# A change to a kernel

A Trainium2 kernel in raw Bass. Each change is traced through the code before it is run; then its result is given, and at the end why.

## The inputs

From the reference program:

~~~python
kernel_name = 'mk_seq_postln_d1_jaxref_r4_94fb8f'
~~~

The reference program's inputs, by name, type and shape:

~~~text
L0_attn_x: float32 [4, 1024, 256]
L0_attn_W_attn: float32 [768, 256]
L0_attn_b_attn: float32 [768]
L0_attn_W_proj: float32 [256, 256]
L0_attn_b_proj: float32 [256]
L0_attn_rel_emb: float32 [32, 16]
L0_ffn_gate_w: float32 [2, 256]
L0_ffn_w1: float32 [2, 256, 1024]
L0_ffn_b1: float32 [2, 1024]
L0_ffn_w2: float32 [2, 1024, 256]
L0_ffn_b2: float32 [2, 256]
L0_ffn_sw1: float32 [256, 1024]
L0_ffn_sb1: float32 [1024]
L0_ffn_sw2: float32 [1024, 256]
L0_ffn_sb2: float32 [256]
~~~

## The kernel

This version passes the check below. Parts that the changes do not touch are left out, as marked.

~~~python
from contextlib import ExitStack
import numpy as np
import concourse.bass as bass
from concourse import mybir
F32 = mybir.dt.float32
F32R = mybir.dt.float32r
I32 = mybir.dt.int32
BF16 = mybir.dt.bfloat16
ALU = mybir.AluOpType
ACT = mybir.ActivationFunctionType
AX = mybir.AxisListType
P = 128
B, T, C = 4, 1024, 256
H, D = 16, 16
HID = 1024
E = 2
KC = C // P
TT = 512
NB = TT // P
TILES = B * T // TT
TPB = T // TT
HC = HID // P
UH = 4
UNITS = H // UH
KB = T // P
BUCKETS = 32
WIN = 2 * P
NPART = 2
STACK = 3 * D
GUARD = 2
KROWS = STACK + GUARD
ROWS_H = 64
EPS = 1e-5
ROW = C + 8
# ... lines 35 to 51 left out
def output_pieces():
    summed, out = set(), []
    for s, blocks in enumerate(STEPS):
        pieces = []
        for half, j, q, w, col in blocks:
            at = q
            while at < q + w:
# ... lines 59 to 64 left out
                at = end
# ... lines 66 to 83 left out
def bucket_rows():
# ... lines 85 to 90 left out
    rows = np.zeros((BUCKETS, 3 * P), np.float32)
# ... lines 92 to 94 left out
def build(nc, x, w_attn, b_attn, w_proj, b_proj, rel_emb, gate_w, w1, b1, w2, b2, sw1, sb1, sw2, sb2,
          buckets, out):
    with ExitStack() as ctx:
        def sb(name, shape, dt=F32):
            return ctx.enter_context(nc.sbuf_tensor(name, shape, dt))
        def dram(name, shape, dt):
            return nc.dram_tensor(name, shape, dt, kind="Internal").ap()
        x_tiles = x.rearrange("b t c -> (b t) c").rearrange("(n k p) c -> p n k c", k=NB, p=P)
# ... lines 103 to 105 left out
        ident = sb("ident", [P, P])
        y_at = region(nc, ctx, "y_all", KC * B * T * 4)
        y_t = overlay(nc, "y_t", [P, KC, B * T], F32, y_at)
        wp_hi = sb("wp_hi", [P, KC, C], F32R)
        wp_lo = sb("wp_lo", [P, KC, C], F32R)
        bp_row = sb("bp_row", [P, C])
        slots = ctx.enter_context(nc.psum_tensor("slots", [P, SLOTS, 2, TT], F32))
        o_ps = ctx.enter_context(nc.psum_tensor("o_ps", [P, 2, TT], F32))
# ... lines 114 to 116 left out
        TILE_BYTES = NB * ROW * 4
        work_at = region(nc, ctx, "work", 8 * TILE_BYTES)
        shared_at = region(nc, ctx, "shared", 8 * NB * C * 4)
        v_all = overlay(nc, "v_all", [P, B * KB, C], F32, work_at)
# ... lines 121 to 127 stand in the diff
        shared_raw = overlay(nc, "shared_raw", [P, 2, KC * HID], F32, shared_at + 4 * NB * C * 4)
        with ExitStack() as held:
            bias_t = held.enter_context(nc.sbuf_tensor("bias_t", [P, H, WIN], F32))
            wide = held.enter_context(nc.sbuf_tensor("wide", [1, 1], I32))
            neg_guard = held.enter_context(nc.sbuf_tensor("neg_guard", [P, 1], F32))
            guard_fill = held.enter_context(nc.sbuf_tensor("guard_fill", [P, GUARD, P], F32R))
            k_st = held.enter_context(nc.sbuf_tensor("k_st", [P, 2, UH // 2, T], F32R))
            q_first = held.enter_context(nc.sbuf_tensor("q_first", [P, UH // 2, T], F32R))
            q_second = held.enter_context(nc.sbuf_tensor("q_second", [P, UH // 2, T], F32R))
            v_st = held.enter_context(nc.sbuf_tensor("v_st", [P, UNITS, KB, UH, 2 * D], F32))
            st_ld = [ctx.enter_context(nc.semaphore(f"st_ld{i}")) for i in range(2)]
# ... lines 139 to 178 left out
class Ready:
    def __init__(self, nc, keep):
        def sem(name):
            return keep.enter_context(nc.semaphore(name))
# ... lines 183 to 191 left out
        self.shared_low = sem("shared_low_ready")
# ... lines 193 to 195 left out
def load_parts(sp, q_rows, k_rows, first, k_st, q_st, loaded):
    for side in range(2):
        at = ROWS_H * side
        heads = slice(first + side, first + side + UH - 1, 2)
        sp.dma_start(k_st[at:at + 2 * D].bitcast(F32), k_rows[0:2 * D, heads]).then_inc(loaded, 16)
        sp.dma_start(k_st[at + 2 * D:at + 3 * D].bitcast(F32), k_rows[0:D, heads]).then_inc(loaded, 16)
        sp.dma_start(q_st[at:at + D].bitcast(F32), q_rows[0:D, heads]).then_inc(loaded, 16)
        sp.dma_start(q_st[at + D:at + 3 * D].bitcast(F32), q_rows[0:2 * D, heads]).then_inc(loaded, 16)
def unit_rows(qk_d, b, g):
    rows = qk_d.rearrange("b c n (d h) t -> b c (n d) h t", d=D)
# ... lines 206 to 208 left out
def load_guard(sp, guard_d, b, g, q_st, loaded):
    rows = guard_d[bass.ds(b, 1)].rearrange("o g h t -> (o g) h t")
    for side in range(2):
        at = ROWS_H * side + STACK
        heads = slice(UH * g + side, UH * g + side + UH - 1, 2)
        sp.dma_start(q_st[at:at + GUARD].bitcast(F32), rows[:, heads]).then_inc(loaded, 16)
def region(nc, ctx, name, size):
    at = -(-nc.sbuf_base // 32) * 32
    ctx.enter_context(nc.sbuf_tensor(name, [P, size // 4], F32))
# ... lines 218 to 220 left out
PRODUCTS = [(0, 0), (0, 1), (1, 0)]
# ... lines 222 to 230 left out
def project_in(nc, keep, ready, slots, o_ps, ident, wp_hi, wp_lo, bp_row, v_all, shared_at, y_at, bias_t, wide, neg_guard, guard_fill, qk_d, guard_d, pad_row, rs_at,
               k_st, v_st, q_first, q_second, st_ld, x_tiles, w_attn, b_attn, w_proj, b_proj, rel_emb, buckets):
    HG = H // KC
    with ExitStack() as ctx:
        def sb(name, shape, dt=F32):
            return ctx.enter_context(nc.sbuf_tensor(name, shape, dt))
        def sem(name):
            return keep.enter_context(nc.semaphore(name))
# ... lines 239 to 247 left out
        xt = [sb("xt_hi", [P, TPB, KC, TT], F32R), overlay(nc, "xt_lo", [P, TPB, KC, TT], F32R, rs_at)]
        NC = 2 * KC
        parts = overlay(nc, "parts", [P, 2, NC, NPART, TT], F32R, y_at)
# ... lines 251 to 511 left out
        def tensor(pe):
            def turn(n, t):
                pe.wait_ge(x_ld[t], 16 * (n // TPB + 1) if isinstance(n, int) else 16 * (turn.b + 1))
                if not (isinstance(n, int) and n == 0):
                    pe.wait_ge(xt_l, n)
                if not (isinstance(n, int) and n <= 1):
                    pe.wait_ge(normed, 2 * (n - 1))
                for kc in range(KC):
                    for k in range(NB):
                        ins = pe.transpose(slots[:, 0, kc, P * k:P * k + P], x_in[:, t, k, P * kc:P * kc + P], ident[:, :])
                ins.then_inc(xt_ps, 1)
# ... lines 523 to 605 left out
def exact_maxima(nc, keep, ready, slots, o_ps, ident, bias_t, wide, qk_d, guard_d, q_first, q_second, st_ld, shared_at):
    HG = H // KC
    STEPS_C = HG * KB
    PARTS_DMAS = 8
    with ExitStack() as ctx:
        def sb(name, shape, dt=F32):
            return ctx.enter_context(nc.sbuf_tensor(name, shape, dt))
        def sem(name):
            return keep.enter_context(nc.semaphore(name))
# ... lines 615 to 623 left out
        def sync(sp):
            rows = qk_d.rearrange("b c n (d h) t -> b c (n d) h t", h=HG)
# ... lines 626 to 648 left out
        def vector(dve):
            dve.wait_ge(ready.wide, 1)
            with dve.If(dve.value_load(wide[:, :], min_val=0, max_val=1) != 0):
# ... lines 652 to 659 left out
                with dve.Fori(0, B) as b:
                    with dve.Fori(0, KC) as c:
                        for h in range(HG):
                            for qb in range(KB):
# ... lines 664 to 671 left out
                                dve.tensor_tensor(row[:, first:first + width], row[:, first:first + width],
                                                  bias_q[:, bass.ds(c * HG + h, 1), WIN - width:WIN].rearrange("p o x -> p (o x)"),
                                                  ALU.add).then_inc(added, 1)
# ... lines 675 to 678 left out
                    dve.tensor_scalar(neg[:, :], o_ps[:, 0, 0:P], -1.0, None, ALU.mult).then_inc(neg_ok, 1)
# ... lines 680 to 683 left out
                    dve.tensor_tensor(neg_parts[:, 1], neg[:, :], neg_parts[:, 0].bitcast(F32), ALU.subtract).then_inc(split, 1)
                dve.wait_ge(neg_out, 16 * GUARD * (B + 1))
            dve.sem_inc(ready.decided, 1)
        def tensor(pe):
            pe.wait_ge(ready.wide, 1)
            with pe.If(pe.value_load(wide[:, :], min_val=0, max_val=1) != 0):
# ... lines 690 to 703 left out
                with pe.Fori(0, B) as b:
                    with pe.Fori(0, KC) as c:
                        for h in range(HG):
                            if h % UH == 0:
                                pe.wait_ge(all_ld, 16 * PARTS_DMAS * (2 * (KC * b + c) + h // UH + 1))
                            for qb in range(KB):
                                k = KB * h + qb
                                pe.wait_ge(maxed, STEPS_C * (KC * b + c) + k + 1)
                                for a in range(qb // NB + 1):
                                    w = min(P * (qb + 1) - TT * a, TT)
                                    at = ROWS_H * (h % 2)
# ... lines 715 to 721 left out
                    pe.transpose(o_ps[:, 0, 0:P], most[:, :], ident[:, :]).then_inc(most_ps, 1)
# ... lines 723 to 725 left out
def attend(nc, keep, ready, slots, o_ps, v_all, bias_t, neg_guard, y_t, qk_d, guard_d, k_st, v_st, q_st, st_ld, shared_at,
           shared_w, shared_raw, sw1, sw2, tile, divide, rs_row, xs_d, base_d, pad_row):
    with ExitStack() as ctx:
        def sb(name, shape, dt=F32):
            return ctx.enter_context(nc.sbuf_tensor(name, shape, dt))
        def sem(name):
            return keep.enter_context(nc.semaphore(name))
        probs = sb("probs", [P, PBUFS, 2, TT])
        o_sb = overlay(nc, "o_sb", [P, UNITS, T], F32, shared_at)
        sums, rsums = divide.sums, divide.rsums
# ... lines 736 to 742 stand in the diff
        SB = SU * UNITS
        NEAR_U = len(NEAR_STEPS) * PAIRS
        HG = H // KC
        EVAC1, EVAC0, INVERT = (1, 1), (NSTEP - 1, 1), (0, 1)
        y_out, rs_in, y_norm = divide.y_out, divide.rs_in, divide.y_norm
# ... lines 748 to 750 left out
        def fetch_sums(sp, b):
            sp.wait_ge(rs_out, 16 * (b + 1))
            sp.wait_ge(y_norm, b + 1)
# ... lines 754 to 758 left out
        def sync(sp):
# ... lines 760 to 769 left out
            def move_unit(b, g):
                dst = sp.snap(b * T) if not isinstance(b, int) else b * T
                sp.wait_ge(o_ev, 2 * (UNITS * b + g + 1))
                for j in range(UH):
# ... lines 774 to 785 stand in the diff
                             src.rearrange("(k p) c -> p k c", p=P)).then_inc(sw_ld, 16)
            sp.wait_ge(ready.norms, TILES)
            for t in range(TPB):
# ... lines 789 to 797 stand in the diff
                load_stacks(b, 3)
                if before:
                    fetch_sums(sp, b - 1)
                move_unit(b, 1)
                if after:
                    load_stacks(b + 1, 0)
                if 1 <= b <= 2:
                    load_shared(b - 1)
                move_unit(b, 2)
# ... lines 807 to 818 stand in the diff
        def gpsimd(pool):
            def load_v(b, g):
                src = v_all[:, bass.ds(KB * b, KB), UH * D * g:UH * D * (g + 1)]
                pool.tensor_copy(v_st[:, g, :, :, 0:D], src.rearrange("p k (h d) -> p k h d", d=D)).then_inc(v_in, 1)
            pool.sem_inc(y_norm, 1)
            pool.wait_ge(ready.v, TPB)
# ... lines 825 to 827 left out
            for g in range(1, UNITS):
                load_v(0, g)
            pool.wait_ge(ready.v, TILES)
            def body(b, before, after):
# ... lines 832 to 837 stand in the diff
                    if after:
# ... lines 839 to 850 stand in the diff
                for g in range(UNITS):
                    for s in range(NSTEP):
                        w = sum(x_[3] for x_ in STEPS[s])
                        for pair in range(PAIRS):
                            k = SU * g + PAIRS * s + pair
                            if s in NEAR_STEPS:
                                act.wait_ge(biased, NEAR_U * (UNITS * b + g) + PAIRS * NEAR_STEPS.index(s) + pair + 1)
# ... lines 858 to 862 left out
                            if before or g >= AP_UNITS:
                                nc.scalar.activation(dst, src, ACT.Exp).then_inc(exped, 1)
                            else:
# ... lines 866 to 878 stand in the diff
                if half == 0 and not (isinstance(b, int) and b == 0):
                    dve.wait_ge(y_out[g], 16 * UH * b)
                    dve.wait_ge(sum_in, 16 * UH * b)
# ... lines 882 to 892 stand in the diff
                if (s, pair) == EVAC1:
                    if g >= 1:
                        evacuate(b, g - 1, 1)
                    elif before:
                        evacuate(b - 1, UNITS - 1, 1)
# ... lines 898 to 901 left out
            def body(b, before, after):
                for g in range(UNITS):
                    for s in range(NSTEP):
                        if s in NEAR_STEPS:
                            for pair in range(PAIRS):
# ... lines 907 to 909 left out
                                for col, w, first in near(STEPS[s]):
                                    tile = slots[:, k % SLOTS, :, col:col + w]
                                    ins = dve.tensor_tensor(tile, tile, bias_t[:, h0:h0 + 2, first:first + w], ALU.add)
                                ins.then_inc(biased, 1)
                                between(b, g, s, pair, before, after)
                        else:
                            for pair in range(PAIRS):
# ... lines 917 to 928 stand in the diff
                buf = g % 2
                k = PAIRS * i + pair
                if s == 0 and pair == 0:
# ... lines 932 to 937 left out
                for half, j, q, w, col in STEPS[s]:
                    q0 = TT * half + q
                    for h in range(2):
                        at = ROWS_H * h
# ... lines 942 to 945 left out
            def outputs(b, i, before):
# ... lines 947 to 949 left out
                if s == 0:
                    if i == 0 and not before:
                        pe.wait_ge(ones_ok, 3)
                    pe.wait_ge(v_in, UNITS * b + g + 1)
                pe.wait_ge(exped, SB * b + k + PAIRS)
                for i2, (half, j, q, w, col, first, last) in enumerate(pieces):
                    if first and (before or g):
                        pe.wait_ge(o_ev, 2 * (UNITS * b + g) + half - 1)
# ... lines 958 to 968 left out
            def ahead(b, i, pair, before, after):
                n = UNITS * NSTEP
                if i < n:
                    scores(b, i, pair, not before)
                elif after:
                    scores(b + 1, i - n, pair, False)
            def body(b, before, after):
                for i in range(UNITS * NSTEP):
                    for pair in range(PAIRS):
                        ahead(b, i + 2, pair, before, after)
# ... lines 979 to 985 stand in the diff
        return stage
M = 1 + E
NQ = M * HC
class Division:
    pass
def division(nc, ctx, y_t, rs_row):
    step = Division()
    step.y_out = [ctx.enter_context(nc.semaphore(f"y_out{g}")) for g in range(UNITS)]
    step.sums = ctx.enter_context(nc.sbuf_tensor("sums", [UH * UNITS * KB, P], F32))
    step.rsums = ctx.enter_context(nc.sbuf_tensor("rsums", [UH * UNITS * KB, P], F32))
    step.rs_in = ctx.enter_context(nc.semaphore("rs_in"))
    step.y_norm = ctx.enter_context(nc.semaphore("y_norm"))
    RS_DMAS = 2 * UH
    def batch(pool, b):
        pool.wait_ge(step.rs_in, 16 * RS_DMAS * (b + 1))
        for g in range(UNITS):
            pool.wait_ge(step.y_out[g], 16 * UH * (b + 1))
        y = y_t[:, :, bass.ds(b * T, T)]
        pool.tensor_tensor(y, y, rs_row[:, :, :], ALU.mult).then_inc(step.y_norm, 1)
    step.batch = batch
# ... lines 1006 to 1012 stand in the diff
        return ctx.enter_context(nc.semaphore(name))
    def place(name, i, shape, dt):
        return overlay(nc, name, shape, dt, work_at + TILE_BYTES * i)
    x_sb = [place("x_sb0", 0, [P, NB, C], F32)[:, :, :], sb("x_sb1", [P, NB, C])[:, :, :]]
    x1 = [place(f"x1_{i}", 1 + i, [P, NB, ROW], F32) for i in range(2)]
    base = place("base", 3, [P, NB, C], F32)[:, :, :]
    yh, yl, xt_hi, xt_lo = (place(name, 4 + i, [P, KC, TT], F32R)[:, :, :]
                            for i, name in enumerate(("yh", "yl", "x1t_hi", "x1t_lo")))
# ... lines 1021 to 1024 left out
    b1_c = sb("b1_c", [P, M, HC])
    eps_c = sb("eps_c", [P, 1])
    stats = sb("stats", [P, NB, 6]); mv = sb("mv", [P, NB, 2]); sd = sb("sd", [P, NB]); rstd = sb("rstd", [P, NB])
    two_banks = slots[:, 1]
    ld_b1 = sem("ld_b1")
# ... lines 1030 to 1036 stand in the diff
        for i in range(M):
            pool.dma_start(b1_c[:, i, :], b1_d[i].rearrange("(k p) -> p k", p=P),
                         allow_slow_non_contiguous=True).then_inc(ld_b1, 16)
    def load_x(sp, t):
        if t >= 2:
            sp.wait_ge(r_ok, t - 1)
        sp.dma_start(x_sb[t % 2], x_tiles[:, t]).then_inc(x_ld2[t % 2], 16)
# ... lines 1044 to 1054 stand in the diff
            act.wait_ge(divide.y_norm, B + 1)
# ... lines 1056 to 1085 stand in the diff
        dve.wait_ge(rstd_ok, t + 1)
        r = x1[t % 2][:, :, 0:C]
        for k in range(NB):
            dve.tensor_scalar(r[:, k], r[:, k], mv[:, k, 0:1], rstd[:, k:k + 1], ALU.subtract, ALU.mult
# ... lines 1090 to 1111 stand in the diff
    steps.x1 = x1
    steps.base = base
    steps.y2 = y2
    steps.o_out = o_out
    steps.xs_sb = xs_sb
    steps.bs_sb = bs_sb
    steps.b1_c = b1_c
    steps.ld_b1 = ld_b1
    steps.load_b1 = load_b1
    steps.first_high_y = first_high_y
    steps.xt_hi = xt_hi
    steps.xt_lo = xt_lo
    steps.eps_c = eps_c
    steps.x_tiles = x_tiles
    steps.yh_ok = yh_ok
    steps.yl_ok = yl_ok
    steps.proj_ps = proj_ps
    steps.r_ok = r_ok
    steps.x1_ok = x1_ok
    steps.xt_ps2 = xt_ps2
    steps.xl_ok = xl_ok
    steps.l1_ps = l1_ps
    steps.xs_done = xs_done
    steps.acc_ok = acc_ok
    steps.load_x = load_x
    steps.residual = residual
    steps.low_y = low_y
    steps.high_y = high_y
    steps.root1 = root1
    steps.high_x1 = high_x1
    steps.norm1 = norm1
    steps.norm1_end = norm1_end
# ... lines 1144 to 1149 stand in the diff
    def sb(name, shape, dt=F32):
        return ctx.enter_context(nc.sbuf_tensor(name, shape, dt))
    def sem(name):
        return ctx.enter_context(nc.semaphore(name))
    x1, base, xt_hi, xt_lo = tile.x1, tile.base, tile.xt_hi, tile.xt_lo
    xs_sb, bs_sb = tile.xs_sb, tile.bs_sb
    r_ok, x1_ok, xl_ok, xt_ps2 = tile.r_ok, tile.x1_ok, tile.xl_ok, tile.xt_ps2
    l1_ps, eps_c, b1_c, xs_done, acc_ok = tile.l1_ps, tile.eps_c, tile.b1_c, tile.xs_done, tile.acc_ok
# ... lines 1158 to 1208 left out
    LAST_T = TILES - 1
# ... lines 1210 to 1222 left out
    PROJ_AT, LN1_AT, PLACE_AT = 1, 2, 4
# ... lines 1224 to 1231 left out
    def blocks(u):
        return NB if u < LAST_U else NB // 2
    def cols(t):
        return slice(NB * t, NB * t + NB)
    def sync_start(sp):
        sp.wait_ge(ready.outputs, NSTEP * PAIRS * UNITS * B)
# ... lines 1238 to 1242 left out
    def sync(sp):
# ... lines 1244 to 1280 left out
        sp.wait_ge(tile.yl_ok, TILES)
# ... lines 1282 to 1284 left out
        sp.wait_ge(tile.proj_ps, TILES)
# ... lines 1286 to 1292 left out
        for j in range(EXP_TILES - 2):
# ... lines 1294 to 1296 left out
            sp.wait_ge(l1_ps, HC * (FIRST + j + 1))
            load_weights(j + 2)
            sp.wait_ge(acc_ok, NB * (FIRST + j + 1))
# ... lines 1300 to 1306 stand in the diff
        pool.affine_select(out=before_m[:, :], in_=every_m[:, :], compare_op=ALU.is_gt, fill=0.0, base=0,
                           pattern=[[1, P]], channel_multiplier=-1).then_inc(made, 1)
        pool.iota(token_id[:, :], pattern=[[P, TILES * NB]], base=0, channel_multiplier=1,
                  allow_small_or_imprecise_dtypes=True).then_inc(made, 1)
        pool.iota(tile_start[:, :], pattern=[[TT, TILES]], base=TT // 2, channel_multiplier=0,
                  allow_small_or_imprecise_dtypes=True).then_inc(made, 1)
        for i in range(2):
            pool.memset(x1[i][:, :, C + 1:ROW], 0.0).then_inc(made, 1)
        def scatter(rows, src, t, done):
            for k in range(NB):
                pool.indirect_dma_start(rows[:, :], bass.IndirectOffsetOnAxis(slot_i[:, t % 2, k:k + 1], 0),
# ... lines 1318 to 1353 left out
        for j in range(EXP_TILES):
            if j < 2:
                e = expert[j]
            else:
                e = pool.value_load(expert_i[0:1, j:j + 1], min_val=0, max_val=1)
                pool.wait_ge(hf_ok, HC * (FIRST + j - 1))
# ... lines 1360 to 1366 left out
            pool.tensor_tensor(bs_sb[j % 2][:, 0:nk, :], bs_sb[j % 2][:, 0:nk, :],
                               other_row[:, bass.ds(e, 1), :].to_broadcast([P, nk, C]), ALU.add).then_inc(bs_ok, 1)
# ... lines 1369 to 1371 left out
    def scalar(act):
        act.wait_ge(tile.ld_b1, 16 * M)
        def root2(j):
            act.wait_ge(mv2_ok, NB * (j + 1))
            nc.scalar.activation(sd2[:, :], mv2[:, :, 1], ACT.Sqrt, bias=eps_c[:, 0:1]).then_inc(sd2_ok, 1)
# ... lines 1377 to 1383 stand in the diff
            for q in range(HC):
                n = HC * u + q
                bias = b1_c[:, 0, q:q + 1] if u < FIRST else b1_cur[:, (u - FIRST) % 2, q:q + 1]
# ... lines 1387 to 1389 left out
                w = P * blocks(u)
# ... lines 1391 to 1394 left out
                nc.scalar.activation(h_hi[:, n % 3, 0:w], h_f[:, q % 2, 0:w], ACT.Copy).then_inc(hh_ok, 1)
# ... lines 1396 to 1405 left out
            for n in pieces_after(u):
                act.wait_ge(w_ld[n], 16)
                nc.scalar.activation(piece(n, experts_w[0]), piece(n, experts_raw), ACT.Copy).then_inc(w_hi_ok, 1)
        for k in range(blocks(LAST_U)):
            root2_last(k)
    def vector(dve):
        def gate(t, e):
            if t == 0:
                dve.wait_ge(ld_gate, 16 * E)
            dve.wait_ge(x1_ok, NB * (t + 1))
# ... lines 1416 to 1421 left out
        def count(t):
            dve.wait_ge(score_ok, E * NB * (t + 1))
            dve.tensor_tensor(picked[:, cols(t)], score[:, 1], score[:, 0], ALU.is_gt).then_inc(m_ok, 1)
# ... lines 1425 to 1431 left out
            dve.tensor_copy(x1[t % 2][:, :, C], token_id[:, cols(t)]).then_inc(id_col, 1)
            if t:
                dve.wait_ge(slot_ok, t)
            dve.tensor_tensor(lead[:, :], picked[:, cols(t)], from_end[:, cols(t)], ALU.mult).then_inc(lead_ok, 1)
            for k in range(NB):
                n = NB * t + k
                dve.wait_ge(seen_ok, n + 1)
                dve.tensor_tensor(seen[:, n + 1:n + 2], seen[:, n:n + 1], picked[:, n:n + 1], ALU.add).then_inc(seen_ok, 1)
            dve.wait_ge(lead_ok, 2 * t + 1)
            dve.tensor_tensor(lead[:, :], lead[:, :], token_id[:, cols(t)], ALU.add).then_inc(lead_ok, 1)
        def place(t):
# ... lines 1443 to 1446 left out
            dve.tensor_tensor(slot_i[:, t % 2, :], lead[:, :], place_bank, ALU.subtract).then_inc(slot_ok, 1)
            if t == LAST_T:
# ... lines 1449 to 1455 left out
                dve.tensor_reduce(full[:, 0:1], second[:, 0:TILES], AX.X, ALU.add).then_inc(first_ok, 1)
# ... lines 1457 to 1464 left out
                dve.tensor_scalar(row_f[:, 0:TILES], row_f[:, 0:TILES], -float(TT // 2), None, ALU.add).then_inc(first_ok, 1)
# ... lines 1466 to 1470 left out
        def other_constants():
            dve.wait_ge(ld_row, 16 * M)
            dve.tensor_tensor(base0[:, :], b2_r[:, 0], b2_r[:, 1], ALU.add).then_inc(sum_ok, 1)
            dve.wait_ge(sum_ok, 1)
            dve.tensor_tensor(base0[:, :], base0[:, :], b2_r[:, 2], ALU.add).then_inc(sum_ok, 1)
        def add_part(n):
# ... lines 1477 to 1481 left out
            for i in range(NB):
# ... lines 1483 to 1486 left out
                else:
                    dve.wait_ge(part_ok, HC * e + q)
                    dve.scalar_tensor_tensor(other_row[:, e], chunk, r, other_row[:, e], ALU.mult, ALU.add).then_inc(part_ok, 1)
# ... lines 1490 to 1507 left out
        def norm2(j):
# ... lines 1509 to 1512 left out
            for k in range(NB):
                dve.bn_aggr(mv2[:, k], stats2[:, k]).then_inc(mv2_ok, 1)
# ... lines 1515 to 1523 left out
        def finish():
            j = EXP_TILES - 1
            def sums(k):
                dve.wait_ge(last_ps, k + 1)
                dve.tensor_tensor(y2[:, k], acc_bank[k], bs_sb[j % 2][:, k], ALU.add).then_inc(acc_ok, 1)
                dve.wait_ge(acc_ok, NB * (FIRST + j) + k + 1)
                dve.bn_stats(stats2[:, k], y2[:, k]).then_inc(st2_ok, 1)
                dve.wait_ge(st2_ok, NB * j + k + 1)
                dve.bn_aggr(mv2[:, k], stats2[:, k]).then_inc(mv2_ok, 1)
# ... lines 1533 to 1544 left out
        for u in range(LAST_U + 1):
            for q in range(HC):
# ... lines 1547 to 1567 left out
                if u and q == LN1_AT:
                    for p_ in pieces_after(u - 1):
                        dve.wait_ge(w_hi_ok, p_ + 1)
                        dve.tensor_tensor(piece(p_, experts_w[1]), piece(p_, experts_raw),
                                          piece(p_, experts_w[0]).bitcast(F32), ALU.subtract).then_inc(w_lo_ok, 1)
# ... lines 1573 to 1592 left out
    def tensor(pe):
        def constants():
            pe.wait_ge(one_ok, 1)
            pe.wait_ge(part_ok, E * HC)
            pe.wait_ge(r_ok, CONST_U + 2)
# ... lines 1598 to 1600 left out
        def find_places(t):
# ... lines 1602 to 1604 left out
            pe.wait_ge(xl_ok, t + 1)
            if t < LAST_T:
                pe.wait_ge(r_ok, t + 2)
# ... lines 1608 to 1612 left out
        def turn_rows(j):
            pe.wait_ge(xs_ld[j % 2], 16 * (j // 2 + 1))
            pe.wait_ge(xl_ok, FIRST + j)
            if j == 0:
                pe.wait_ge(route_ok, 2)
            for kc in range(KC):
                for k in range(blocks(FIRST + j)):
                    ins = pe.transpose(slots[:, 1, kc, P * k:P * k + P], xs_sb[j % 2][:, k, P * kc:P * kc + P],
                                       ident[:, :])
            ins.then_inc(xt_ps2, 1)
# ... lines 1623 to 1629 stand in the diff
                    pe.wait_ge(cur_ld[(u - FIRST) % 2], 32 * ((u - FIRST) // 2 + 1))
# ... lines 1631 to 1636 stand in the diff
                                    start=(i == 0 and kc == 0), stop=(i == 2 and kc == KC - 1))
            ins.then_inc(l1_ps, 1)
        def output(u, q, e):
            n = HC * u + q
# ... lines 1641 to 1646 stand in the diff
                for i, (a, w) in enumerate(PRODUCTS):
                    ins = pe.matmul(acc_bank[k], (h_hi, h_lo)[a][:, n % 3, P * k:P * k + P],
                                    w2_chunk(u, w, q, e),
                                    start=(q == 0 and i == 0), stop=(q == HC - 1 and i == 2))
                if u == LAST_U and q == HC - 1:
                    ins.then_inc(last_ps, 1)
            if not (u == LAST_U and q == HC - 1):
                ins.then_inc(l2_done, 1)
        e = None
        for u in range(LAST_U + 1):
            if u >= FIRST:
                e = pe.value_load(expert_i[0:1, u - FIRST:u - FIRST + 1], min_val=0, max_val=1)
            if u == LAST_T:
                find_places(u)
            hidden(u, 0)
            hidden(u, 1)
# ... lines 1663 to 1669 stand in the diff
                    find_places(u)
                if u == CONST_U and q == CONST_AT:
                    pe.wait_ge(slot_ok, u + 1)
                    constants()
                if q == turn_at(u):
# ... lines 1675 to 1678 left out
                    if u < LAST_T:
# ... lines 1680 to 1686 left out
def token(t):
    return bass.ds(t * TT, TT)
# ... lines 1689 to 1706 left out
~~~

## The check

Each version is built for the chip and then run in the instruction-level simulator with its race detector on. The run must end, and the outputs must be finite and agree with the reference within bounds. A version can fail by a data race, a semaphore race, a deadlock, NaN or inf, wrong values, a read of memory that it has not written, or a refusal by the build. The simulator fills memory that was never written with NaN and refuses most reads of bytes that still belong to an earlier tile.

## Change 1, to the kernel above

~~~diff
--- before.py
+++ after.py
@@ -121,7 +121,7 @@
         rs_row = ctx.enter_context(nc.sbuf_tensor("rs_row", [P, KC, T], F32, side="right"))
         rs_at = nc.sbuf_top
         divide = division(nc, ctx, y_t, rs_row)
-        tile = tile_steps(nc, ctx, slots, ident, y_t, wp_hi, wp_lo, bp_row, work_at, TILE_BYTES, x_tiles,
+        tile = tile_steps(nc, ctx, slots, o_ps, ident, y_t, wp_hi, wp_lo, bp_row, work_at, TILE_BYTES, x_tiles,
                           [sb1] + [b1[e] for e in range(E)], divide)
         shared_w = (overlay(nc, "shared_hi", [P, 2, KC * HID], F32R, shared_at),
                     overlay(nc, "shared_lo", [P, 2, KC * HID], F32R, shared_at + 4 * NB * C * 4))
@@ -736,7 +736,7 @@
         rsum_d = nc.dram_tensor("rsum_d", [UH, UNITS, T], F32, kind="Internal").ap()
         ones_ok = ready.ones; v_in = sem("v_in")
         s_ps = sem("s_ps"); biased = sem("biased"); exped = sem("exped"); pv_read = ready.outputs; o_ev = sem("o_ev")
-        sum_in = sem("sum_in")
+        sum_in = sem("sum_in"); sum_first = sem("sum_first")
         rsum_ok = sem("rsum_ok"); rs_out = sem("rs_out")
         sw_ld = sem("sw_ld"); sw_high = sem("sw_high"); sw_low = ready.shared_low
         SU = NSTEP * PAIRS
@@ -774,12 +774,13 @@
                     base = D * (UH * (g % 2) + j)
                     sp.dma_start(y_t[base:base + D, g // 2, bass.ds(dst, T)], o_sb[32 * j:32 * j + D, g, :]
                                  ).then_inc(y_out[g], 16)
-            def move_sums(b):
-                sp.wait_ge(o_ev, 2 * UNITS * (b + 1))
+            def move_sums(b, units, landed):
+                sp.wait_ge(o_ev, 2 * (UNITS * b + units.stop))
                 for j in range(UH):
-                    sp.dma_start(sums[UNITS * KB * j:UNITS * KB * (j + 1), :],
-                                 o_sb[32 * j + D:32 * j + D + 1].rearrange("o g (k q) -> o (g k) q", q=P)
-                                 ).then_inc(sum_in, 16)
+                    at = UNITS * KB * j
+                    sp.dma_start(sums[at + KB * units.start:at + KB * units.stop, :],
+                                 o_sb[32 * j + D:32 * j + D + 1, units].rearrange("o g (k q) -> o (g k) q", q=P)
+                                 ).then_inc(landed, 16)
             def load_shared(i):
                 src = (sw1, sw2)[i]
                 sp.dma_start(shared_raw[:, i].rearrange("p (k c) -> p k c", c=src.shape[1]),
@@ -789,9 +790,13 @@
                 sp.wait_ge(ready.stored[t], 16 * 2 * KC * B)
             def body(b, before, after):
                 if before:
-                    move_sums(b - 1)
+                    move_sums(b - 1, slice(0, UNITS), sum_in)
                     move_unit(b - 1, UNITS - 1)
                 load_stacks(b, 2)
+                if not after:
+                    sp.wait_ge(v_in, UNITS * B)
+                    tile.load_x(sp, 0)
+                    tile.load_x(sp, 1)
                 if before:
                     spread_sums(sp, b - 1)
                 move_unit(b, 0)
@@ -807,12 +812,10 @@
                 if after:
                     load_stacks(b + 1, 1)
                 else:
-                    sp.wait_ge(v_in, UNITS * B)
-                    tile.load_x(sp, 0)
-                    tile.load_x(sp, 1)
+                    move_sums(b, slice(0, UNITS - 1), sum_first)
             batches(sp, B - 1, body)
-            move_sums(B - 1)
             move_unit(B - 1, UNITS - 1)
+            move_sums(B - 1, slice(UNITS - 1, UNITS), sum_in)
         def sync_end(sp):
             spread_sums(sp, B - 1)
             fetch_sums(sp, B - 1)
@@ -832,6 +835,13 @@
                 if before:
                     pool.wait_ge(pv_read, SB * b)
                     load_v(b, UNITS - 1)
+                if not after:
+                    pool.wait_ge(v_in, UNITS * B)
+                    pool.wait_ge(y_norm, 2)
+                    for t in range(TPB):
+                        tile.first_high_y(pool, t)
+                        tile.low_y(pool, t)
+                        tile.residual(pool, t)
                 for g in range(1, UNITS):
                     if g == UNITS - 1 and before:
                         divide.batch(pool, b - 1)
@@ -839,12 +849,17 @@
                         pool.wait_ge(pv_read, SB * b + SU * g)
                         load_v(b + 1, g - 1)
             batches(pool, B - 1, body)
-            pool.wait_ge(v_in, UNITS * B)
-            pool.wait_ge(y_norm, 2)
-            tile.first_high_y(pool)
-            tile.residual(pool, 0)
-            tile.low_y(pool, 0)
-            tile.residual(pool, 1)
+            def split_shared(n, i, cols):
+                pool.tensor_copy(shared_w[0][:, i, cols], shared_raw[:, i, cols]).then_inc(sw_high, 1)
+                pool.wait_ge(sw_high, n)
+                pool.tensor_tensor(shared_w[1][:, i, cols], shared_raw[:, i, cols], shared_w[0][:, i, cols].bitcast(F32), ALU.subtract
+                                   ).then_inc(sw_low, 1)
+            pool.wait_ge(sw_ld, 32)
+            pool.wait_ge(sum_first, 16 * UH)
+            for g in range(UNITS - 1):
+                pool.wait_ge(y_out[g], 16 * UH * B)
+            split_shared(1, 0, slice(0, KC * HID))
+            split_shared(2, 1, slice(0, T))
         def scalar(act):
             act.wait_ge(ready.guard, 1)
             def body(b, before, after):
@@ -866,13 +881,12 @@
                                 nc.scalar.activation(dst, src, ACT.Exp, bias=neg_guard[:, 0:1]).then_inc(exped, 1)
             batches(act, B - 1, body)
             tile.root1(act, 0)
+            tile.high_x1(act, 0, NB)
             act.wait_ge(sw_ld, 32)
-            for g in range(UNITS):
-                act.wait_ge(y_out[g], 16 * UH * B)
+            act.wait_ge(y_out[UNITS - 1], 16 * UH * B)
+            act.wait_ge(sw_low, 2)
             act.wait_ge(sum_in, 16 * UH * B)
-            nc.scalar.activation(shared_w[0][:, 0], shared_raw[:, 0], ACT.Copy).then_inc(sw_high, 1)
-            tile.high_x1(act, 0, NB)
-            nc.scalar.activation(shared_w[0][:, 1], shared_raw[:, 1], ACT.Copy).then_inc(sw_high, 1)
+            nc.scalar.activation(shared_w[0][:, 1, T:], shared_raw[:, 1, T:], ACT.Copy).then_inc(sw_high, 1)
         def vector(dve):
             def evacuate(b, g, half):
                 dve.wait_ge(pv_read, SB * b + SU * g + PAIRS * HALF_END[half])
@@ -882,11 +896,13 @@
                 dve.tensor_copy(o_sb[:, g, TT * half:TT * half + TT], o_ps[:, half]).then_inc(o_ev, 1)
             def invert(b):
                 dve.wait_ge(sum_in, 16 * UH * (b + 1))
+                if b == B - 1:
+                    dve.wait_ge(sum_first, 16 * UH)
                 dve.wait_ge(y_norm, b + 1)
                 dve.reciprocal(rsums[:, :], sums[:, :]).then_inc(rsum_ok, 1)
-            def shared_low(i):
-                dve.wait_ge(sw_high, i + 1)
-                dve.tensor_tensor(shared_w[1][:, i], shared_raw[:, i], shared_w[0][:, i].bitcast(F32), ALU.subtract
+            def second_low():
+                dve.wait_ge(sw_high, 3)
+                dve.tensor_tensor(shared_w[1][:, 1, T:], shared_raw[:, 1, T:], shared_w[0][:, 1, T:].bitcast(F32), ALU.subtract
                                   ).then_inc(sw_low, 1)
             dve.wait_ge(ready.bias, 1)
             def between(b, g, s, pair, before, after):
@@ -917,12 +933,13 @@
                                 between(b, g, s, pair, before, after)
             batches(dve, B - 1, body)
             evacuate(B - 1, UNITS - 1, 1)
-            tile.norm1(dve, 0)
+            for side in range(2):
+                tile.first_sum(dve, side)
+            tile.norm1_end(dve, 0)
+            tile.second_sum(dve)
+            tile.low_x1(dve, 0, NB)
+            second_low()
             invert(B - 1)
-            tile.norm1_end(dve, 0)
-            shared_low(0)
-            tile.low_x1(dve, 0, NB)
-            shared_low(1)
         def tensor(pe):
             def scores(b, i, pair, first):
                 g, s = i // NSTEP, i % NSTEP
@@ -979,7 +996,9 @@
                     outputs(b, i, before)
             batches(pe, B - 1, body)
             pe.wait_ge(exped, SB * B)
-            tile.project(pe, 0)
+            tile.project_first(pe)
+            pe.wait_ge(o_ev, 2 * UNITS * B)
+            tile.project_second(pe)
             tile.turn(pe, 0)
         stage = Stage(sync, gpsimd, scalar, vector, tensor)
         stage.sync_end = sync_end
@@ -1006,7 +1025,7 @@
     return step
 class TileSteps:
     pass
-def tile_steps(nc, ctx, slots, ident, y_t, wp_hi, wp_lo, bp_row, work_at, TILE_BYTES, x_tiles, b1_d, divide):
+def tile_steps(nc, ctx, slots, o_ps, ident, y_t, wp_hi, wp_lo, bp_row, work_at, TILE_BYTES, x_tiles, b1_d, divide):
     def sb(name, shape, dt=F32):
         return ctx.enter_context(nc.sbuf_tensor(name, shape, dt))
     def sem(name):
@@ -1030,7 +1049,7 @@
     x_ld2 = [sem("x_ld20"), sem("x_ld21")]; yh_ok = sem("yh_ok"); yl_ok = sem("yl_ok"); xb_ok = sem("xb_ok"); proj_ps = sem("proj_ps")
     r_ok = sem("r_ok"); st_ok = sem("st_ok"); mv_ok = sem("mv_ok"); sd_ok = sem("sd_ok"); rstd_ok = sem("rstd_ok")
     x1_ok = sem("x1_ok"); xt_ps2 = sem("xt_ps2"); xh_ok = sem("xh_ok"); xl_ok = sem("xl_ok")
-    eps_ok = sem("eps_ok")
+    eps_ok = sem("eps_ok"); half_ps = sem("half_ps"); half_r = sem("half_r"); xh_half = sem("xh_half")
     l1_ps = sem("l1_ps")
     xs_done = [sem("xs_done0"), sem("xs_done1")]; acc_ok = sem("acc_ok")
     def load_b1(pool):
@@ -1044,11 +1063,14 @@
     def residual(pool, t):
         pool.wait_ge(x_ld2[t % 2], 16 * (t // 2 + 1))
         pool.tensor_tensor(x_sb[t % 2], x_sb[t % 2], bp_row[:, :].unsqueeze(1).to_broadcast([P, NB, C]), ALU.add).then_inc(xb_ok, 1)
-    def first_high_y(pool):
-        pool.tensor_copy(yh, y_t[:, :, 0:TT]).then_inc(yh_ok, 1)
+    def y_parts(t):
+        return (xt_hi, xt_lo) if t == 1 else (yh, yl)
+    def first_high_y(pool, t):
+        pool.tensor_copy(y_parts(t)[0], y_t[:, :, token(t)]).then_inc(yh_ok, 1)
     def low_y(eng, t):
+        hi, lo = y_parts(t)
         eng.wait_ge(yh_ok, t + 1)
-        eng.tensor_tensor(yl, y_t[:, :, token(t)], yh.bitcast(F32), ALU.subtract).then_inc(yl_ok, 1)
+        eng.tensor_tensor(lo, y_t[:, :, token(t)], hi.bitcast(F32), ALU.subtract).then_inc(yl_ok, 1)
     def high_y(act, t):
         act.wait_ge(proj_ps, t)
         if t * TT == (B - 1) * T:
@@ -1056,30 +1078,51 @@
         nc.scalar.activation(yh, y_t[:, :, token(t)], ACT.Copy).then_inc(yh_ok, 1)
     def root1(act, t):
         act.wait_ge(mv_ok, NB * (t + 1))
+        act.wait_ge(eps_ok, 1)
         nc.scalar.activation(sd[:, :], mv[:, :, 1], ACT.Sqrt, bias=eps_c[:, 0:1]).then_inc(sd_ok, 1)
     def high_x1(act, u, blocks):
         act.wait_ge(xt_ps2, u + 1)
         if u:
             act.wait_ge(l1_ps, HC * u)
+        if u == 0:
+            act.wait_ge(proj_ps, 2)
+            nc.scalar.activation(xt_hi[:, 0], two_banks[:, 0], ACT.Copy).then_inc(xh_half, 1)
+            nc.scalar.activation(xt_hi[:, 1], two_banks[:, 1], ACT.Copy).then_inc(xh_ok, 1)
+            return
         w = P * blocks
         nc.scalar.activation(xt_hi[:, :, 0:w], two_banks[:, :, 0:w], ACT.Copy).then_inc(xh_ok, 1)
+    def moments(dve, t, blocks):
+        for k in blocks:
+            dve.bn_stats(stats[:, k], x1[t % 2][:, k, 0:C]).then_inc(st_ok, 1)
+        dve.wait_ge(st_ok, NB * t + blocks[-1] + 1)
+        for k in blocks:
+            dve.bn_aggr(mv[:, k], stats[:, k]).then_inc(mv_ok, 1)
+    def first_sum(dve, side):
+        blocks = range(NB // 2 * side, NB // 2 * side + NB // 2)
+        rows = slice(blocks.start, blocks.stop)
+        if side == 0:
+            dve.memset(eps_c[:, :], EPS).then_inc(eps_ok, 1)
+            dve.wait_ge(xb_ok, 1)
+        dve.wait_ge(proj_ps if side else half_ps, 1)
+        dve.tensor_tensor(x1[0][:, rows, 0:C], slots[:, 1, side].rearrange("p (k c) -> p k c", c=C), x_sb[0][:, rows], ALU.add
+                          ).then_inc(r_ok if side else half_r, 1)
+        dve.wait_ge(r_ok if side else half_r, 1)
+        moments(dve, 0, blocks)
+    def second_sum(dve):
+        dve.wait_ge(proj_ps, 2)
+        dve.wait_ge(xb_ok, 2)
+        dve.tensor_tensor(x1[1][:, :, 0:C], o_ps[:, :].rearrange("p a (k c) -> p (a k) c", c=C), x_sb[1], ALU.add
+                          ).then_inc(r_ok, 1)
     def norm1(dve, t):
-        if t == 0:
-            dve.memset(eps_c[:, :], EPS).then_inc(eps_ok, 1)
-            dve.wait_ge(eps_ok, 1)
-        dve.wait_ge(proj_ps, t + 1)
-        dve.wait_ge(xb_ok, t + 1)
         if t >= 2:
+            dve.wait_ge(proj_ps, t + 1)
+            dve.wait_ge(xb_ok, t + 1)
             dve.wait_ge(xs_done[t % 2], 16 * NB * (t // 2))
             dve.wait_ge(acc_ok, NB * (t - 1))
-        r = x1[t % 2][:, :, 0:C]
-        dve.tensor_tensor(r, two_banks.rearrange("p a (k c) -> p (a k) c", c=C), x_sb[t % 2], ALU.add).then_inc(r_ok, 1)
+            dve.tensor_tensor(x1[t % 2][:, :, 0:C], two_banks.rearrange("p a (k c) -> p (a k) c", c=C), x_sb[t % 2], ALU.add
+                              ).then_inc(r_ok, 1)
         dve.wait_ge(r_ok, t + 1)
-        for k in range(NB):
-            dve.bn_stats(stats[:, k], r[:, k]).then_inc(st_ok, 1)
-        dve.wait_ge(st_ok, NB * (t + 1))
-        for k in range(NB):
-            dve.bn_aggr(mv[:, k], stats[:, k]).then_inc(mv_ok, 1)
+        moments(dve, t, range(NB))
     def norm1_end(dve, t):
         dve.wait_ge(sd_ok, t + 1)
         dve.reciprocal(rstd[:, :], sd[:, :]).then_inc(rstd_ok, 1)
@@ -1090,22 +1133,38 @@
                               ).then_inc(x1_ok, 1)
     def low_x1(dve, u, blocks):
         w = P * blocks
+        if u == 0:
+            dve.wait_ge(xh_half, 1)
+            dve.tensor_tensor(xt_lo[:, 0], two_banks[:, 0], xt_hi[:, 0].bitcast(F32), ALU.subtract)
+            dve.wait_ge(xh_ok, 1)
+            dve.tensor_tensor(xt_lo[:, 1], two_banks[:, 1], xt_hi[:, 1].bitcast(F32), ALU.subtract).then_inc(xl_ok, 1)
+            return
         dve.wait_ge(xh_ok, u + 1)
         dve.tensor_tensor(xt_lo[:, :, 0:w], two_banks[:, :, 0:w], xt_hi[:, :, 0:w].bitcast(F32), ALU.subtract
                           ).then_inc(xl_ok, 1)
+    def project_blocks(pe, t, blocks, banks):
+        parts = y_parts(t)
+        for k in blocks:
+            for i, (a, w) in enumerate(PRODUCTS):
+                for kc in range(KC):
+                    ins = pe.matmul(banks[:, k // 2, C * (k % 2):C * (k % 2) + C],
+                                    parts[a][:, kc, P * k:P * k + P], (wp_hi, wp_lo)[w][:, kc, :],
+                                    start=(i == 0 and kc == 0), stop=(i == 2 and kc == KC - 1))
+        return ins
     def project(pe, t):
         pe.wait_ge(yl_ok, t + 1)
+        project_blocks(pe, t, range(NB), slots[:, 1]).then_inc(proj_ps, 1)
+    def project_first(pe):
+        pe.wait_ge(yl_ok, 1)
+        project_blocks(pe, 0, range(NB // 2), slots[:, 1]).then_inc(half_ps, 1)
+        project_blocks(pe, 0, range(NB // 2, NB), slots[:, 1]).then_inc(proj_ps, 1)
+    def project_second(pe):
+        pe.wait_ge(yl_ok, 2)
+        project_blocks(pe, 1, range(NB), o_ps).then_inc(proj_ps, 1)
+    def turn(pe, t):
         for k in range(NB):
-            for i, (a, w) in enumerate(PRODUCTS):
-                for kc in range(KC):
-                    ins = pe.matmul(slots[:, 1, k // 2, C * (k % 2):C * (k % 2) + C],
-                                    (yh, yl)[a][:, kc, P * k:P * k + P], (wp_hi, wp_lo)[w][:, kc, :],
-                                    start=(i == 0 and kc == 0), stop=(i == 2 and kc == KC - 1))
-        ins.then_inc(proj_ps, 1)
-    def turn(pe, t):
-        pe.wait_ge(x1_ok, NB * (t + 1))
-        for kc in range(KC):
-            for k in range(NB):
+            pe.wait_ge(x1_ok, NB * t + k + 1)
+            for kc in range(KC):
                 ins = pe.transpose(slots[:, 1, kc, P * k:P * k + P], x1[t % 2][:, k, P * kc:P * kc + P], ident[:, :])
         ins.then_inc(xt_ps2, 1)
     steps = TileSteps()
@@ -1144,6 +1203,11 @@
     steps.low_x1 = low_x1
     steps.project = project
     steps.turn = turn
+    steps.first_sum = first_sum
+    steps.second_sum = second_sum
+    steps.project_first = project_first
+    steps.project_second = project_second
+    steps.xh_ok = xh_ok
     return steps
 def feed_forward(nc, ctx, ready, slots, o_ps, ident, shared_w, shared_raw, shared_at, y_at, xs_d, base_d, pad_row, out_rows, gate_w,
                  w1, w2, b2s, tile, divide):
@@ -1300,7 +1364,6 @@
             load_base(j + 2)
         sp.wait_ge(out_done, 16 * (NB * TILES + blocks(LAST_U)))
     def gpsimd(pool):
-        tile.low_y(pool, 1)
         pool.wait_ge(ready.outputs, NSTEP * PAIRS * UNITS * B)
         pool.memset(every_m[:, :], 1.0).then_inc(made, 1)
         pool.wait_ge(made, 1)
@@ -1377,7 +1440,6 @@
         def root2_last(k):
             act.wait_ge(mv2_ok, NB * (EXP_TILES - 1) + k + 1)
             nc.scalar.activation(sd2[:, k:k + 1], mv2[:, k, 1:2], ACT.Sqrt, bias=eps_c[:, 0:1]).then_inc(sd2_ok, 1)
-        tile.high_y(act, 1)
         for u in range(LAST_U + 1):
             if u >= FIRST:
                 act.wait_ge(b1_ok, u - FIRST + 1)
@@ -1623,7 +1685,7 @@
         def hidden(u, q):
             n = HC * u + q
             if q == 0:
-                pe.wait_ge(xl_ok, u + 1)
+                pe.wait_ge(tile.xh_ok, u + 1)
                 if u == 0:
                     pe.wait_ge(ready.shared_low, 1)
                 if u >= FIRST:
@@ -1631,6 +1693,8 @@
             if n >= 2:
                 pe.wait_ge(hf_ok, n - 1)
             for i, (a, w) in enumerate(PRODUCTS):
+                if q == 0 and a:
+                    pe.wait_ge(xl_ok, u + 1)
                 for kc in range(KC):
                     ins = pe.matmul(l1_bank[q % 2][:, 0:P * blocks(u)], w1_of(u, w)[:, kc, P * q:P * q + P],
                                     (xt_hi, xt_lo)[a][:, kc, 0:P * blocks(u)],
@@ -1641,6 +1705,9 @@
             pe.wait_ge(hl_ok, n + 1)
             if n == 0:
                 pe.wait_ge(ready.shared_low, 2)
+                pe.wait_ge(r_ok, 2)
+            if n == HC // 2:
+                pe.wait_ge(ready.shared_low, 3)
             for k in range(blocks(u)):
                 if q == 0 and u:
                     pe.wait_ge(acc_ok, NB * (u - 1) + k + 1)
@@ -1663,7 +1730,7 @@
             for q in range(HC):
                 if q + 2 < HC:
                     hidden(u, q + 2)
-                if u < LAST_T and q == PROJ_AT:
+                if 0 < u < LAST_T and q == PROJ_AT:
                     pe.wait_ge(xl_ok, u + 1)
                     tile.project(pe, u + 1)
                 if u < LAST_T and q == PLACE_AT:
~~~

### Trace

1. The diff, hunk by hunk.
 - `tile_steps` gains `o_ps`.
 - `sum_first` is new. `move_sums` takes units and a semaphore.
 - Sync issues `load_x(0)` and `load_x(1)` earlier in the last body, and splits the last sums.
 - Pool splits y tiles 0 and 1 in the last body, then splits the shared weights except units' last quarter.
 - ACT and DVE keep only columns T: of `shared_w[.][:, 1]`. `invert(B - 1)` moves last.
 - PE projects tile 0 in halves into `slots[:, 1]` and tile 1 into `o_ps`.
 - Tile 1's y parts live in `xt_hi`/`xt_lo`. `half_ps`, `half_r` and `xh_half` are new.
 - `turn` waits per block. `hidden` waits `xh_ok`, then `xl_ok`. `output` waits `r_ok` 2 and `shared_low` 3.
 - Two feed-forward calls for tile 1 vanish, and the projection at u = 0 is dropped.

2. Work region. Do the early x loads and y splits overwrite live V? `v_all` takes 4*8*256*4 = 32768 bytes, nearly all of 8*4224 = 33792. `v_in` counts 4 for batch 0, 9 for units 0..2 of batches 1..3, 2 for unit 3 of batches 1 and 2: 15. `load_v(3, 3)` makes 16 = `UNITS * B`. Sync and Pool both wait for 16, and Pool performs that load before its wait. Closed by `pool.wait_ge(v_in, UNITS * B)` and its sync twin.

3. Does the early placement hang? In the last body sync does `move_sums(2)`, `move_unit(2, 3)`, `load_stacks(3, 2)`, then waits 16. Pool reaches 16 after `pv_read` SB*3, meaning batch 2's outputs, and V units 0..2 of batch 3 are already loaded. Pool's `residual` needs the x loads, which sync issues right after. Only then does Pool need `rs_in` for `divide.batch(2)`; sync's `spread_sums(2)` follows the x loads and needs `invert(2)`, whose `y_norm` 3 comes from batch 1, already done. No cycle.

4. Sums. Rows are 32j + 8g + k. For j = 1 the first call fills 32..55 and the second 56..63. `sum_first` reaches 64; `sum_in` reaches 192 + 64 = 256 = 16*UH*B. `invert(3)` waits on both. First-part writes land after `spread_sums(2)`, which passes on the inverse, so the old `sums` have been read. The waits are `o_ev` 30 and 32, matching units 0..2 and 3. In `if b == B - 1`, could b be a register? Sync's `if 1 <= b <= 2: load_shared(b - 1)` indexes a Python tuple, so the same helper `batches` hands over integers there.

5. Shared weights. `o_sb` is 4 units of 4096 bytes at `shared_at`. `shared_hi[:, 0]` covers units 0 and 1, `[:, 1, 0:T]` unit 2, `[:, 1, T:]` unit 3. Pool waits `sum_first` 64 and `y_out[0..2]` 256 before writing the first three. ACT waits `y_out[3]` 256 and `sum_in` 256 before unit 3. `shared_lo` lies exactly on `shared_raw`, and every subtraction is elementwise in place after its high part (`sw_high` n, or 3). Is a count ambiguous? Pool gives `sw_high` 1 and 2; ACT gives 3 after `sw_low` 2. DVE gives `sw_low` 3 after `sw_high` 3. Each value has one maker.

6. PE use. Columns 0:T of the second weight hold chunks 0..3, T: chunks 4..7. `output` waits 2 at n = 0 and 3 at `n == HC // 2` = 4. The first weight is complete at 1.

7. Projection. Blocks 0 and 1 go to bank `slots[:, 1, 0]`, 2 and 3 to bank 1. `first_sum(0)` reads bank 0 after `half_ps` while PE writes bank 1. Each six-matmul group ends before the next start, so clearing a bank's bits costs no partial sum, by the Trainium skill's PSUM page, "The four PSUM rules". `project_second` writes `o_ps` after `o_ev` 32, all evacuations. Its readers and writers next: `second_sum` reads after `proj_ps` 2, and PE `output` waits `r_ok` 2.

8. Could `hidden(0, 0)` hit `o_ps` before that wait? It waits only `xh_ok` 1 before its first matmul. The definitions of `l1_bank` and `acc_bank` are left out; no printed line puts `l1_bank` there, and the wait placed in `output` fits accumulators in `o_ps`. Unresolved, but nothing printed makes it a fault.

9. `xt_hi`/`xt_lo` hold tile 1's y. `high_x1(0)` waits `proj_ps` 2 before overwriting `xt_hi`; DVE writes `xt_lo` only after `second_sum` waited `proj_ps` 2. In the split readout ACT reads bank 0, then bank 1 while DVE reads bank 0 after `xh_half`; DVE reads bank 1 after `xh_ok`. No bank is shared at once, which the Trainium skill's PSUM page forbids even for two reads. The first subtraction has no increment; the second's, later on the strict FIFO DVE queue, raises `xl_ok`, as the bias additions do with `biased`.

10. Counts. `r_ok` becomes 1 at side 1 and 2 at `second_sum`; `norm1(1)` waits 2; tile 2 makes 3. `st_ok` waits are 2, 4, 8. `proj_ps` is 1, 2, then 3 from `project(2)` at u = 1. `load_x(2)` waits `r_ok` 1, after both halves read `x_sb[0]`. `eps_ok` is now awaited by ACT. `x1_ok` k+1 in `turn` matches one increment per block; all reads of the projection precede the first of them.

11. Removed ordering. Tile 1's low split used to follow `divide.batch(2)`, so `proj_ps` ordered later reads of y. Now it precedes it. Does `high_y(4)`, reading batch 2, race with that division? ACT has waited `sw_low` 2, made by Pool after the last body and so after `batch(2)`. Batch 1 was divided before the early split. Tile 6 waits `y_norm` B+1. Pool's feed-forward memsets still wait for all `ready.outputs`, when `probs`, bias and stacks have been read.

12. End cycle. DVE: first sums, `norm1_end`, second sum, low parts, `second_low`, `invert`. ACT: root, high x1, then waits on sync's last DMAs and Pool. PE: projections, `turn`. Sync's last transfers need only DVE's last evacuation, ahead of `first_sum`. Pool's split needs sync only. `sync_end` then gets `rsum_ok`. No edge points back.

13. Forecast: the counts, overlays and bank hand-offs all close. The riskiest new access is the shared split over `o_sb`, closed by `sum_first`, `y_out[g]` and `sum_in`. The residual doubt is the unprinted bank layout behind `hidden(0, 0)`. A pass is expected.

Verdict before the run: it passes the check (chance of passing: 82 in 100).

### Result

The version passed the check. It also gave the right result on a Trainium2 chip.

## Why change 1 passed

A near version failed with a semaphore race:

~~~text
SemaphoreRace: Activation (I-2996) increments semaphore 204:sw_high from 2 to 3 and is not ordered after Pool (I-1308)'s wait for it >= 1, which can be met by Pool (I-1306) (incremented it to 1) and also by this update: on hardware the wait may pass after either.
~~~

From that version to this one:

~~~diff
--- before.py
+++ after.py
@@ -885,4 +885,5 @@
             act.wait_ge(sw_ld, 32)
             act.wait_ge(y_out[UNITS - 1], 16 * UH * B)
+            act.wait_ge(sw_low, 2)
             act.wait_ge(sum_in, 16 * UH * B)
             nc.scalar.activation(shared_w[0][:, 1, T:], shared_raw[:, 1, T:], ACT.Copy).then_inc(sw_high, 1)
~~~

The riskiest place is the shared-weight split, where Pool and Activation both raise `sw_high`. In `split_shared`, Pool raises it to 1 and waits for at least 1, then raises it to 2 and waits for at least 2. Activation adds the third increment after its copy of `T:`. Its waits on `sw_ld`, `y_out[UNITS - 1]` and `sum_in` depend on sync's transfers and do not show that Pool has passed its own waits.

The message names this gap. Activation's step from 2 to 3 is not ordered after Pool's wait for at least 1, which Pool's own increment to 1 is meant to meet. If Activation ran early, its increment could meet that wait while Pool's high copy was unfinished, and the subtraction would read `shared_w[0]` too soon.

`act.wait_ge(sw_low, 2)` prevents this. Pool raises `sw_low` to 2 with its second subtraction, which stands behind both `sw_high` waits. The rule comes from the message: an increment that could also meet a wait must be ordered after it, or after the increments that the wait counted.

The memory handoff is closed separately. `sum_first`, `y_out[g]` and `sum_in` hold the writes to `shared_w` until `o_sb` has been read.

The trace in hindsight. Step 5 decided it: it assigns `sw_high` 1 and 2 to Pool and 3 to Activation "after `sw_low` 2", the line the near version lacked. "Each value has one maker" would not be enough without that order.

Step 8 is false where it says "It waits only `xh_ok` 1 before its first matmul". At u = 0 and q = 0, `hidden` also executes `pe.wait_ge(ready.shared_low, 1)`. That wait does not order `second_sum` either, so the question about `l1_bank` stood. Step 8 rested on the left-out bank definitions and step 4 on `spread_sums`, whose definition is left out. The pass shows that the checker found no conflict in either place; the chip run gave the right result.

To carry over. When work on one semaphore is divided between two engines, check that the second engine's increment is ordered after every earlier wait it could also meet, or after the increments that such a wait counted, not only that its data is free.
